# A change to a kernel

A Trainium2 kernel in raw Bass. Each change is traced through the code before it is run; then its result is given, and at the end why.

## The inputs

From the reference program:

~~~python
kernel_name = 'mk_gnn_resnorm_d2_gnn_r8_7613c3'
~~~

The reference program's inputs, by name, type and shape:

~~~text
x: float32 [12500, 32]
src: int32 [212500]
dst: int32 [212500]
edge_attr_32: float32 [212500, 32]
edge_type_86: int32 [212500]
L0_gnn_W1: float32 [96, 64]
L0_gnn_b1: float32 [64]
L0_gnn_W2: float32 [64, 32]
L0_gnn_b2: float32 [32]
L1_gnn_weight: float32 [16, 32, 32]
L1_gnn_w_comp: float32 [86, 16]
L1_gnn_self_loop_weight: float32 [32, 32]
L1_gnn_A1_w: float32 [32, 32]
L1_gnn_A1_b: float32 [32]
L1_gnn_A2_w: float32 [32, 32]
L1_gnn_A2_b: float32 [32]
L1_gnn_rel_emb: float32 [86, 32]
~~~

## The kernel

This version passes the check below. Parts that the changes do not touch are left out, as marked.

~~~python
from contextlib import ExitStack
import numpy as np
import concourse.bass as bass
from concourse import mybir
P = 128
N_NODES, N_EDGES = 12500, 212500
F = 32
HID = 64
BASES = 16
TYPE_ROWS = 96
STREAMS = 4
LEN = 512
TILES = LEN // P
SLOTS = STREAMS * TILES
STEPS = -(-N_EDGES // (STREAMS * LEN))
STEPS += -STEPS % 8
STREAM = STEPS * LEN
EDGES = STREAMS * STREAM
ROW = EDGES // P
NODE_COLS = -(-N_NODES // P)
NODES = P * NODE_COLS
CHUNK = 14
CHUNKS = NODE_COLS // CHUNK
GROUPS = [(a, min(a + 4, CHUNK)) for a in range(0, CHUNK, 4)]
SHIFT = 16384
SEARCH = 11
SEARCHES = (NODE_COLS + 1) // SEARCH
EARLY_COLS = 5 * SEARCH - 1
COUNTS_ALONE = 8
HALVES = [(0, 1024), (1024, ROW)]
PARTS = 3
KCH = BASES // 4
BIG = 3.0e38
EPS = 1e-5
PRE = 8
AHEAD = 4
HOT = 3
HOTS = (2, 3, 3, 3)
EARLY1 = 2
EARLY_TILES = EARLY1 * SLOTS - 4
FIRST_HOT1 = 6
LAST_HOT1 = STEPS - 2
FEW_HOT = STEPS - 5
PIECES = {1: (2, 4), 2: (5, 8), 3: (7, 12)}
HOTS1 = (1,)
PIECES1 = {1: (0, 0, 6, 11, 11, 16, 21)}
PICK = 14
CLASSES = NODES // (PICK * P)
HOT_COLS = STEPS * HOT
CLASS_COLS = HOT_COLS + EARLY_TILES
C_BANK = [(2, 3, 6)[n % 3] for n in range(SLOTS - 1)] + [3]
C_FREE = [max(m for m in range(-SLOTS, n) if C_BANK[m % SLOTS] == C_BANK[n]) + 1 for n in range(SLOTS)]
G_BUFS = 8
BURST = 4
STEP_WORK = 26
PICK_WORK = PARTS * CLASSES
SLACK0 = 120
SLACK1 = 3
ZERO = 2 * ROW
N_ZERO = EDGES * F // (P * ZERO)
LATE = 2 * STREAMS * LEN + G_BUFS * LEN + 2 * STREAMS * LEN
LATE = max(LATE, ZERO + 3 * ROW + ROW + 1 + (NODE_COLS + 1) * P // 2)
fp32, fp16, bf16, i32 = mybir.dt.float32, mybir.dt.float16, mybir.dt.bfloat16, mybir.dt.int32
ALU = mybir.AluOpType
ACT = mybir.ActivationFunctionType
AX = mybir.AxisListType
def bc(ap, shape, axis):
    return ap.unsqueeze(axis).broadcast_to(shape)
class Step:
    def __init__(self, unroll, i, off):
        self.unroll, self.i, self.off = unroll, i, off
        self.known = isinstance(i, int)
        self.at = i * unroll + off
    def plus(self, n):
        return Step(self.unroll, self.i, self.off + n)
    def slot(self, n):
        return self.off % n
    def earlier(self, n):
        return self.i * (self.unroll // n) + self.off // n
    def exists(self):
        return not self.known or 0 <= self.at < STEPS
def hot_count(n):
    return HOTS[n % len(HOTS)] if n < FEW_HOT else 0
def hot_tiles(s):
    return hot_count(s.at) if s.known else HOTS[s.off % len(HOTS)]
def hot1_count(n):
    if not FIRST_HOT1 <= n < LAST_HOT1:
        return 0
    return HOTS1[n % len(HOTS1)] if n < FEW_HOT else 1
def hot1_before(n):
    return sum(hot1_count(m) for m in range(n))
def rows_gathered1(n):
    return SLOTS - (hot1_count(n) if n >= EARLY1 else min(EARLY_TILES - SLOTS * n, SLOTS))
def tiles_of_round(off):
    return off // len(HOTS) * sum(HOTS) + sum(HOTS[:off % len(HOTS)])
def tile_count(s, t):
    if s.known:
        return sum(hot_count(n) for n in range(s.at)) + t
    return s.i * tiles_of_round(s.unroll) + tiles_of_round(s.off) + t
def tile_slot(s, t):
    return (tile_count(s, t) if s.known else tiles_of_round(s.off) + t) % 2
def run_steps(eng, body, unroll, lead=1):
    for n in range(lead * unroll):
        body(Step(unroll, n // unroll, n % unroll))
    with eng.Fori(lead, STEPS // unroll - 1) as i:
        for off in range(unroll):
            body(Step(unroll, i, off))
    for off in range(unroll):
        body(Step(unroll, STEPS // unroll - 1, off))
def each_step(body, unroll):
    for n in range(STEPS):
        body(Step(unroll, n // unroll, n % unroll))
def build(nc, t):
    ctx = ExitStack()
    with ctx:
        def sb(name, shape, dt=fp32):
            return ctx.enter_context(nc.sbuf_tensor(name, shape, dt))
        def dram(name, shape, dt=fp32):
            return nc.dram_tensor(name, shape, dt, kind="Internal").ap()
        def sem(name):
            return ctx.enter_context(nc.semaphore(name))
# ... lines 122 to 131 left out
        onehot_dram = dram("onehot_dram", [STEPS * TYPE_ROWS, STREAMS * LEN], bf16)
        hot_dram = dram("hot_dram", [STEPS * P, max(HOTS1) * CLASSES * P], bf16)
        ident = sb("ident", [P, P])
        w1 = sb("w1", [P, 3, P])
# ... lines 136 to 197 left out
        class_id = sb("class_id", [P, CLASSES])
        lane_id = sb("lane_id", [P, PICK])
        lane = sb("lane", [P, CLASS_COLS])
        lane_hot = sb("lane_hot", [P, HOT, PICK])
        rows_in = sb("rows_in", [P, PRE * SLOTS * F])
        xg0 = rows_in[:, :].rearrange("p (u k f) -> p u k f", u=PRE, f=F)
# ... lines 204 to 206 left out
        def hot1(s):
            n = hot1_count(s.at)
            start = s.slot(2) * max(HOTS1) * CLASSES * P
            return hot1_room[:, start:start + n * CLASSES * P].rearrange("p (c t n) -> p c t n", c=CLASSES, t=n)
        ea = sb("ea", [P, 2, LEN])
# ... lines 212 to 226 left out
        at = [0]
        def part(n):
            at[0] += n
            return late[:, at[0] - n:at[0]]
# ... lines 231 to 237 left out
        at[0] = 0
# ... lines 239 to 244 left out
        at[0] = 0
        class_in = part(HOT * P).bitcast(fp16).rearrange("p (u t n) -> p u t n", u=2, t=HOT)
        picks = part(2 * PICK * F).rearrange("p (u f h) -> p u f h", u=2, h=PICK)
        half_hot = CLASSES * HOT * P // 2
        class_hot = [room[:, 0:half_hot].bitcast(bf16).rearrange("p (c t n) -> p c t n", t=HOT, c=CLASSES)
                     for room in (block_i.bitcast(fp32), lift)]
        x_parts = early[:, 0:PARTS * NODE_COLS * F // 2].bitcast(bf16).rearrange(
            "p (c q n) -> p c q n", c=CLASSES, q=PARTS)
        x_rest = node_b[:, :, :].rearrange("p t f -> p (t f)"), node_c[:, :, :].rearrange("p t f -> p (t f)")
        at[0] = 2 * STREAMS * LEN
        h_rest = part(2 * PICK * F).rearrange("p (k n) -> p k n", k=2)
        early_in = part(TILES * P).bitcast(fp16).rearrange("p (u j n) -> p u j n", u=2, j=TILES)
        early_hot = part(CLASSES * P).bitcast(bf16).rearrange("p (u c n) -> p u c n", u=2, c=CLASSES)
        early_picks = part(2 * PICK * F).rearrange("p (u f h) -> p u f h", u=2, h=PICK)
        at[0] = (2 * STREAMS + G_BUFS + 2 * STREAMS) * LEN
        h_low = part(NODE_COLS * F // 2).bitcast(bf16).rearrange("p (c n) -> p c n", c=CLASSES)
        picks1 = part(max(HOTS1) * PICK * F).rearrange("p (t f h) -> p t f h", f=F, h=PICK)
        h_high = x[:, :, :].rearrange("p t f -> p (t f)").bitcast(bf16).rearrange(
            "p (c q n) -> p c q n", c=CLASSES, q=2)
        h_parts = [h_high[:, :, 0, :], h_high[:, :, 1, :], h_low]
        x_cls = x[:, :, :].rearrange("p (c k) f -> p c k f", c=CLASSES)
        h_cls = h.rearrange("p (c k) f -> p c k f", c=CLASSES)
        def lanes_last(tile):
            return tile.rearrange("p (f k) -> p k f", f=F)
        comp = sb("comp", [P, 2, 2, LEN], bf16)
        query, score = (hid[:, 0, k, :] for k in range(2))
        weight = xt
        node_t = hid[:, 1, 1, :]
        psum = ctx.enter_context(nc.psum_tensor("psum", [P, 8, 512], fp32))
        bank = [psum[:, i, :] for i in range(8)]
        wmsg = bank[7]
        key = bank[0]
        hot_bank = [bank[6 + u][:, 0:PICK * F] for u in range(2)]
        hot_bank1 = [bank[5][:, 0:PICK * F]]
        def hot1_bank(s, t):
            return hot_bank1[t - hot1_count(s.at)]
        lane_v = lane[:, 0:HOT_COLS].rearrange("p (s t) -> p s t", t=HOT)
        early_bank = [bank[2 + u][:, 0:PICK * F] for u in range(2)]
        loaded = sem("loaded")
        heads_in = sem("heads_in")
        search_in = sem("search_in")
        edges_in = sem("edges_in")
        filled = sem("filled")
        zeroed = sem("zeroed")
        parted = sem("parted")
        prepared = sem("prepared")
        lifted = sem("lifted")
        below_ready = sem("below_ready")
        fetched = [sem(f"fetched{u}") for u in range(2)]
        dve_counted = sem("dve_counted")
        act_counted = sem("act_counted")
        rows_read = sem("rows_read")
        placed = sem("placed")
        x_spread = sem("x_spread")
        ends_in = sem("ends_in")
        ends_out = sem("ends_out")
        dve_done = sem("dve_done")
        rows_got = [sem(f"rows_got{c}") for c in range(CHUNKS)]
        border_in = [sem(f"border_in{n}") for n in range(2)]
        centred = sem("centred")
        squared = sem("squared")
# ... lines 306 to 340 left out
        comp_done = sem("comp_done")
        comp_ready = sem("comp_ready")
        rel_done = sem("rel_done")
        key_done = sem("key_done")
        query_ready = sem("query_ready")
        score_ready = sem("score_ready")
        sum_done = sem("sum_done")
# ... lines 348 to 368 left out
        hot1_done = sem("hot1_done")
        hot1_read = sem("hot1_read")
        hot1_ready = sem("hot1_ready")
        lane1_ready = sem("lane1_ready")
# ... lines 373 to 377 left out
        N_CONST = 16
        N_SEARCH = 8
        block = ctx.enter_context(nc.Block())
        def wait_count(eng, s, semaphore, count):
            if s.known and count <= 0:
                return
            eng.wait_ge(semaphore, count)
        def wait_in(eng, s, semaphores, each=16):
            wait_count(eng, s, semaphores[s.slot(len(semaphores))], (s.earlier(len(semaphores)) + 1) * each)
        def gathered0(s, use):
            hots = HOTS[s.slot(PRE) % len(HOTS)]
            return s.earlier(PRE) * 16 * (SLOTS - hots) + use * 16 * (SLOTS - hot_tiles(s))
        def hot(s):
            return not s.known or PRE <= s.at < STEPS
        def pe_picks(s):
            return hot(s) and hot_tiles(s) > 0
        def has_pick(s):
            return hot1_count(s.at) > 0
        def gathered1(s, use):
            past = sum(rows_gathered1(n) for n in range(s.slot(2), s.at, 2))
            return 16 * (past + use * rows_gathered1(s.at))
        def picked_early(s):
            return s.known and s.at < EARLY1
        def early_tiles(s):
            return min(EARLY_TILES - SLOTS * s.at, SLOTS)
        def wait_out(eng, s, semaphores, each=16):
            wait_count(eng, s, semaphores[s.slot(len(semaphores))], s.earlier(len(semaphores)) * each)
        def wait_step(eng, s, semaphore, each=1, lag=0, more=0):
            wait_count(eng, s, semaphore, (s.at - lag + 1) * each + more)
        found = [psum[:, 4 * u:4 * u + 4, :].rearrange("p b n -> p (b n)")[:, 0:ROW] for u in range(2)]
        rows_found = [psum[:, 4 * u + 3, 256:256 + NODE_COLS + 1] for u in range(2)]
# ... lines 409 to 425 left out
        def border_rows(eng, table, n):
            ends = table[EDGES - STREAMS:EDGES, 0:F]
            eng.dma_start(border[:, :, :], ends.partition_broadcast(P)).then_inc(border_in[n], 16)
        @block.sync
        def _(sp):
            def index_load0(s):
                if not s.known or s.at >= PRE:
                    wait_count(sp, s, gathered[0][s.slot(PRE)], gathered0(s, 0))
                sp.dma_start(src_idx[:, s.slot(PRE), :], idx_v[s.at]).then_inc(idx_in[0][s.slot(PRE)], 16)
# ... lines 435 to 445 left out
            sp.dma_start(class_id[:, :], t["class_id"]).then_inc(hot_in, 16)
            sp.dma_start(lane_id[:, :], t["lane_id"]).then_inc(hot_in, 16)
            sp.dma_start(prev_i, t["prev_rows"]).then_inc(edges_in, 16)
            sp.dma_start(type_i, t["type_rows"]).then_inc(edges_in, 16)
            for tile, name in ((row_id, "row_id"),
                               (ident, "ident"), (w1, "w1"), (w2, "w2"), (b1, "b1"), (a1w, "a1w"),
                               (a1b, "a1b"), (a2w, "a2w"), (self_w, "self_w"), (basis, "basis"),
                               (ones_blk, "ones_blk"), (sel_f, "sel"), (x, "x_nodes")):
                every = tuple(slice(None) for _ in tile.shape)
                sp.dma_start(tile[every], t[name]).then_inc(loaded, 16)
            sp.dma_start(b2[:, :], t["b2"].partition_broadcast(P)).then_inc(loaded, 16)
            sp.dma_start(a2b[:, :], t["a2b"].partition_broadcast(P)).then_inc(loaded, 16)
            sp.dma_start(rel[:, :], t["rel"]).then_inc(loaded, 16)
            sp.wait_ge(filled, 1)
            flat = spread[0:EDGES, :].rearrange("e f -> (e f)").rearrange("(k p n) -> k p n", p=P, n=ZERO)
            for k in range(N_ZERO):
                sp.dma_start(flat[k], zero).then_inc(zeroed, 16)
            sp.wait_ge(prepared, 2)
            sp.dma_start(keep_dram.rearrange("(p n) -> p n", p=P), keep_b).then_inc(prepared, 16)
            sp.dma_start(type_dram.rearrange("(p n) -> p n", p=P), type_b).then_inc(prepared, 16)
            sp.wait_ge(prepared, 2 + 32)
            def class_load(s):
                wait_step(sp, s, hot_built, lag=2)
                sp.dma_start(class_in[:, s.slot(2)].rearrange("p t n -> p (t n)"),
                             class_v[s.at].partition_broadcast(P)).then_inc(classes_in[s.slot(2)], 16)
            def hot_save(s):
                wait_step(sp, s, hot_built)
                n = max(HOTS1)
                sp.dma_start(hot_v[s.at][:, 0:n * CLASSES * P].rearrange("p (c t n) -> p c t n", c=CLASSES, t=n),
                             class_hot[s.slot(2)][:, :, HOT - n:HOT, :]).then_inc(hot_saved[s.slot(2)], 16)
            def hot_load(s):
                wait_count(sp, s, hot1_done, hot1_before(s.at - 1))
                sp.dma_start(hot1(s).rearrange("p c t n -> p (c t n)"),
                             hot_v[s.at][:, 0:hot1_count(s.at) * CLASSES * P]).then_inc(hot1_in[s.slot(2)], 16)
            def types_load(s):
                wait_step(sp, s, onehot_ready, lag=2)
                sp.dma_start(types[0:TYPE_ROWS, s.slot(2)], type_v[s.at].partition_broadcast(TYPE_ROWS)).then_inc(types_in[s.slot(2)], 16)
            def onehot_save(s):
                wait_step(sp, s, onehot_ready)
                sp.dma_start(onehot_v[s.at].rearrange("p (g n) -> p g n", g=STREAMS), onehot[0:TYPE_ROWS, s.slot(2)]
                             ).then_inc(onehot_out[s.slot(2)], 16)
            def onehot_load(s):
                wait_step(sp, s, comp_done, lag=2)
                wait_step(sp, s, rel_done, lag=2)
                sp.dma_start(onehot[0:TYPE_ROWS, s.slot(2)], onehot_v[s.at].rearrange("p (g n) -> p g n", g=STREAMS)
                             ).then_inc(onehot_in[s.slot(2)], 16)
            def keep_load(n, s):
                wait_step(sp, s, scanned[n], lag=4)
                for g in range(STREAMS):
                    sp.dma_start(keep[F * g:F * g + F, s.slot(4), :],
                                 keep_v[s.at][g].partition_broadcast(F)).then_inc(keep_in[n][s.slot(4)], 16)
            sp.wait_ge(zeroed, 16 * N_ZERO)
            sp.wait_ge(class_ready, 1)
            sp.dma_start(class_dram.rearrange("(p n) -> p n", p=P), class_no[:, 0:HOT_COLS]).then_inc(class_out, 16)
            sp.dma_start(early_dram.rearrange("(p n) -> p n", p=P), class_no[:, HOT_COLS:CLASS_COLS]
# ... lines 501 to 513 left out
            def loads0(s):
# ... lines 515 to 518 left out
                sp.dma_start(sp_in[:, s.slot(2)], spread_v[s.at]).then_inc(spread_in[0][s.slot(2)], 16)
                wait_step(sp, s, hid_done, each=2, lag=2)
                sp.dma_start(ea[:, s.slot(2), :], ea_v[s.at]).then_inc(ea_in[s.slot(2)], 16)
                keep_load(0, s)
# ... lines 523 to 538 left out
            def early_load(q):
                sp.dma_start(early_in[:, q % 2].rearrange("p j n -> p (j n)"), early_v[q].partition_broadcast(P)
                             ).then_inc(early_loaded[q % 2], 16)
# ... lines 542 to 563 left out
            def x4_load(s):
                u = s.slot(2)
                wait_in(sp, s, xs_out)
                wait_step(sp, s, prod_ready, each=SLOTS, lag=2)
                for k in range(4):
                    sp.dma_start(x4[F * k:F * k + F, u, :, :], xs_dram[u].rearrange("(g f) n -> f g n", f=F)
                                 ).then_inc(x4_in[u], 16)
# ... lines 571 to 599 left out
        def _(pool):
            calls = [0]
            def gather(out, table, index, done):
                calls[0] += 1
                pool.indirect_dma_start(out=out, out_offset=None, in_=table,
                                        in_offset=bass.IndirectOffsetOnAxis(ap=index, axis=0)).then_inc(done, 16)
            def scatter(table, index, rows_, done):
                calls[0] += 1
                pool.indirect_dma_start(out=table, out_offset=bass.IndirectOffsetOnAxis(ap=index, axis=0),
                                        in_=rows_, in_offset=None).then_inc(done, 16)
            def after_search(call, first_call, first_col):
                col = first_col + (call - first_call) * 9 // 10
                if call % BURST == 0 and 0 <= col <= NODE_COLS:
                    pool.wait_ge(fetched[col % 2], 2 * (col // 2 + 1))
# ... lines 614 to 632 left out
            def gathers0(s):
                wait_in(pool, s, idx_in[0])
                wait_step(pool, s, x_turned[0], lag=PRE)
                for k in range(SLOTS - hot_tiles(s)):
                    if s.at >= PRE:
                        after_work(s.at, k)
                    else:
                        after_search(calls[0], 40, 0)
                    gather(xg0[:, s.slot(PRE), k, :], t["x_dram"], src_idx[:, s.slot(PRE), k:k + 1],
                           gathered[0][s.slot(PRE)])
# ... lines 643 to 672 left out
            def gathers1(s):
                wait_count(pool, s, idx_in[1][s.slot(2)], (s.earlier(2) + s.slot(2)) * 16)
                wait_step(pool, s, x_turned[1], lag=2)
                wait_step(pool, s, src_copied, lag=2)
                for k in range(SLOTS - hot1_count(s.at)):
                    if k in (BURST, 2 * BURST, 3 * BURST) and s.at >= 3:
                        pool.wait_ge(coef_done, SLOTS * (s.at - 3) + 10 + k - SLACK1)
                    gather(xg1[:, s.slot(2), k, :], h_dram, src_idx[:, s.slot(2), k:k + 1],
                           gathered[1][s.slot(2)])
# ... lines 682 to 696 left out
        def _(act):
# ... lines 698 to 706 left out
            def store(n, s, tile, view):
                wait_step(act, s, o_ready[n])
                act.dma_start(view[s.at], tile).then_inc(stored[n][s.slot(len(stored[n]))], 16)
            def start_flags(s):
                wait_in(act, s, keep_in[0], 16 * STREAMS)
                wait_step(act, s, scanned[0], lag=2)
                act.activation(fresh[:, s.slot(2), :], keep[:, s.slot(4), :], ACT.Identity, bias=minus_big[:, 0:1],
                               scale=BIG).then_inc(fresh_ready, 1)
            act.wait_ge(filled, 2)
            def one_hot(s):
                u = s.slot(2)
                wait_in(act, s, types_in)
                act.activation(gap[0:TYPE_ROWS, u], types[0:TYPE_ROWS, u], ACT.Square, bias=row_id[0:TYPE_ROWS, 0:1],
                               scale=-1.0).then_inc(type_gap, 1)
                wait_step(act, s, type_gap)
                wait_out(act, s, onehot_out)
                act.activation(onehot[0:TYPE_ROWS, u], gap[0:TYPE_ROWS, u], ACT.Relu, bias=1.0, scale=-1.0
                               ).then_inc(onehot_ready, 1)
            def step0(s):
                u = s.slot(2)
                start_flags(s)
                wait_step(act, s, x_turned[0])
                wait_step(act, s, hid_done, each=2, lag=2)
                act.copy(xt[:, u, :], bank[0][:, :]).then_inc(x_ready[0], 1)
                for q in range(2):
                    wait_step(act, s, hid_done, each=2, more=q - 1)
                    wait_step(act, s, v_done, lag=2)
                    act.activation(hid[:, u, q, :], bank[2 + q][:, :], ACT.Relu,
# ... lines 735 to 743 left out
            def layer_norm(n):
                act.wait_ge(centred, n + 1)
                act.activation(node_c[:, :, :], node_b[:, :, :], ACT.Square).then_inc(squared, 1)
                act.wait_ge(var_ready, n + 1)
                act.activation(stat_b[:, :], stat_a[:, :], ACT.Sqrt, bias=eps[:, 0:1],
                               scale=1.0 / F).then_inc(dev_ready, 1)
            def turned_copy(n):
                act.wait_ge(turned, n + 1)
                if n > 0:
                    act.wait_ge(mapped, n)
                whole = P * sum(b - a == 4 for a, b in GROUPS)
                rest_rows = F * (CHUNK % 4)
                act.copy(node_t[:, 0:whole], bank[6][:, 0:whole])
                act.copy(node_t[0:rest_rows, whole:whole + P],
                         bank[6][0:rest_rows, whole:whole + P]).then_inc(turned_sb, 1)
# ... lines 759 to 761 left out
            def comp_copies(s):
                wait_step(act, s, comp_done)
                for q in range(2):
                    act.copy(comp[:, s.slot(2), q, :], bank[q][:, :]).then_inc(comp_ready, 1)
            def x_copy(s):
                wait_step(act, s, x_turned[1])
                wait_step(act, s, key_done, lag=2)
                wait_out(act, s, xs_out)
                act.copy(xs[:, s.slot(2), :], bank[0][:, :]).then_inc(x_ready[1], 1)
                wait_step(act, s, x_ready[1])
                wait_out(act, s, x4_in, each=64)
                act.dma_start(xs_dram[s.slot(2)], xs[:, s.slot(2), :]).then_inc(xs_out[s.slot(2)], 16)
            def attend(s):
                wait_step(act, s, sum_done)
                act.activation(weight[:, s.slot(2), :], bank[1][:, :], ACT.Tanh, scale=float(F) ** -0.5
                               ).then_inc(weight_ready, 1)
            def src_copy(s):
                if picked_early(s):
                    act.wait_ge(early_ready, SLOTS * s.at + early_tiles(s))
                if not picked_early(s) or s.at == 1:
                    wait_count(act, s, gathered[1][s.slot(2)], gathered1(s, 1))
                if has_pick(s):
                    wait_count(act, s, hot1_ready, hot1_before(s.at + 1))
                wait_out(act, s, stored[1])
                act.copy(out1[s.slot(4)][:, :, F:2 * F], xg1[:, s.slot(2), :, :]).then_inc(src_copied, 1)
            def finish(s):
                wait_step(act, s, o_turned[1])
                act.copy(out1[s.slot(4)][:, :, 0:F], bank[4][:, :].rearrange("p (k f) -> p k f", f=F)
                         ).then_inc(o_ready[1], 1)
                store(1, s, out1[s.slot(4)], sum_v)
            def step1(s):
                ahead, behind = s.plus(1), s.plus(-1)
                attend(s)
                if ahead.exists():
                    comp_copies(ahead)
                if ahead.exists() and not picked_early(ahead):
                    x_copy(ahead)
                    src_copy(ahead)
                if behind.exists():
                    finish(behind)
# ... lines 802 to 815 left out
        def _(dve):
            done = [0]
            def link(ins):
                done[0] += 1
                ins.then_inc(dve_done, 1)
                dve.wait_ge(dve_done, done[0])
# ... lines 822 to 833 left out
            def count(k):
                for q, (a, b) in enumerate(HALVES):
                    dve.wait_ge(fetched[0], 2 * (k // 2) + q + 1)
                    if k > 0:
                        dve.wait_ge(dve_counted, 2 * (k // 2) + q - 1)
                    dve.tensor_scalar(counted[:, 0, a:b], found[0][:, a:b], node_less[:, k:k + 1], None,
                                      ALU.is_lt, ALU.add, accum_out=inside[:, q, k:k + 1]
                                      ).then_inc(dve_counted, 1)
            def table_row(edge, out, a, b):
                link(dve.tensor_scalar(out, edge, float(STREAMS), None, ALU.mult))
                for g in range(1, STREAMS):
                    link(dve.tensor_scalar(past[:, a:b], edge, float(g * STREAM), float(1 - EDGES), ALU.is_ge,
                                           ALU.mult))
                    link(dve.tensor_tensor(out, out, past[:, a:b], ALU.add))
            def place_nodes(a, b):
# ... lines 849 to 855 left out
                for u, cols in enumerate((even, odd)):
                    dve.tensor_scalar(rows_below[:, cols], rows_found[u][:, cols], -1.0, 0.0, ALU.add,
                                      ALU.max).then_inc(rows_read, 1)
                link(dve.tensor_tensor(inside[:, 0, new], inside[:, 0, new], inside[:, 1, new], ALU.add))
                link(dve.tensor_scalar(inside[:, 0, odd], inside[:, 0, odd], 0.5, 0.5 * ROW, ALU.mult, ALU.add))
# ... lines 861 to 871 left out
            def find_classes():
                dve.wait_ge(hot_in, 64)
                link(dve.tensor_copy(hot_f, hot_i))
                link(dve.tensor_scalar(div_i, hot_f, 0.5, 1.0 / PICK, ALU.add, ALU.mult))
                link(dve.tensor_copy(div_f, div_i))
                link(dve.scalar_tensor_tensor(over, div_f, float(PICK), hot_f, ALU.mult, ALU.is_gt))
                link(dve.tensor_tensor(div_f, div_f, over, ALU.subtract))
                link(dve.tensor_copy(class_no, div_f[:, 0:CLASS_COLS]))
                dve.scalar_tensor_tensor(lane[:, :], div_f[:, CLASS_COLS:], -float(PICK), hot_f[:, CLASS_COLS:],
                                         ALU.mult, ALU.add).then_inc(class_ready, 1)
            def split(c, n):
                if n == 0:
                    link(dve.tensor_copy(lanes_last(x_parts[:, c, 0, :]), x_cls[:, c, :, :]))
                elif n == 1:
                    link(dve.tensor_tensor(lanes_last(x_rest[0]), x_cls[:, c, :, :],
                                           lanes_last(x_parts[:, c, 0, :]), ALU.subtract))
                elif n == 2:
                    link(dve.tensor_copy(x_parts[:, c, 1, :], x_rest[0]))
                elif n == 3:
                    link(dve.tensor_tensor(x_rest[1], x_rest[0], x_parts[:, c, 1, :], ALU.subtract))
                else:
                    dve.tensor_copy(x_parts[:, c, 2, :], x_rest[1]).then_inc(parts_ready, 1)
            def build_hot(s, a=0, b=CLASSES):
                u = s.slot(2)
                if a == 0:
                    wait_count(dve, s, classes_in[u], (s.earlier(2) + 1) * 16)
                    wait_count(dve, s, hot_done, tile_count(s.plus(-1), 0))
                    wait_count(dve, s, hot_saved[u], s.earlier(2) * 16)
                tiles = slice(HOT - max(hot_tiles(s), 1), HOT)
                for c in range(a, b):
                    last_ = dve.tensor_scalar(class_hot[u][:, c, tiles, :], class_in[:, u, tiles, :],
                                              class_id[:, c:c + 1], None, ALU.is_equal)
                if b == CLASSES:
                    last_.then_inc(hot_built, 1)
            def find_lanes(s):
                size = [P, hot_tiles(s), PICK]
                lanes = lane_v[:, s.at, HOT - hot_tiles(s):HOT]
                dve.tensor_tensor(lane_hot[:, 0:hot_tiles(s), :], bc(lane_id[:, :], size, 1), bc(lanes, size, 2),
                                  ALU.is_equal).then_inc(lane_ready, 1)
            def pick_tile(s, t):
                size = [P, F, PICK]
                u = tile_slot(s, t)
                wait_step(dve, s, lane_ready)
                wait_count(dve, s, hot_done, tile_count(s, t) + 1)
                wait_count(dve, s, hot_ready, tile_count(s, t) - 1)
                dve.tensor_tensor(picks[:, u], hot_bank[u].rearrange("p (f h) -> p f h", f=F),
                                  bc(lane_hot[:, t, :], size, 1), ALU.mult).then_inc(hot_read, 1)
                wait_count(dve, s, hot_read, tile_count(s, t) + 1)
                dve.tensor_reduce(xg0[:, s.slot(PRE), SLOTS - hot_tiles(s) + t, :],
                                  picks[:, u], AX.X, ALU.add).then_inc(hot_ready, 1)
            def count_and(k):
                count(k)
                n = k // 2 - COUNTS_ALONE
                if n == 0:
                    dve.wait_ge(loaded, 16 * N_CONST)
                if 0 <= n < 5 * CLASSES:
                    split(n // 5, n % 5)
                elif 5 * CLASSES <= n < 6 * CLASSES:
                    build_hot(Step(PRE, 0, 0), n - 5 * CLASSES, n - 5 * CLASSES + 1)
# ... lines 931 to 958 left out
            begin, end = first[:, 0:NODE_COLS], first[:, 1:NODE_COLS + 1]
            link(dve.tensor_scalar(last[:, :], end, -1.0, 0.0, ALU.add, ALU.max))
            table_row(last[:, :], place[:, :], 0, NODE_COLS)
            link(dve.tensor_copy(last_i[:, :], place[:, :]))
# ... lines 963 to 984 left out
            def before(s, tile, start=0.0):
                u = s.slot(2)
                return start if s.known and s.at == 0 else tile[:, 1 - u, LEN - 1:LEN]
            def spread_scan(n, s, b):
                wait_in(dve, s, keep_in[n], 16 * STREAMS)
                wait_step(dve, s, s_turned[n])
                if n == 0:
                    wait_step(dve, s, d_ready[0], lag=1)
                dve.tensor_tensor_scan(dt_[:, s.slot(2), :], keep[:, s.slot(4), :], bank[b][:, :],
                                       before(s, dt_), ALU.mult, ALU.add).then_inc(d_ready[n], 1)
            def step0(s):
                u = s.slot(2)
                wait_step(dve, s, hid_done, each=2, lag=2)
                spread_scan(0, s, 1)
                if hot(s.plus(3)):
# ... lines 1000 to 1008 left out
                dve.tensor_tensor_scan(scan[:, u, :], fresh[:, u, :], bank[4][:, :], before(s, scan, -BIG),
                                       ALU.add, ALU.max).then_inc(scanned[0], 1)
                if pe_picks(n):
                    for t in range(1, hot_tiles(n)):
# ... lines 1013 to 1029 left out
            def build_early(n):
                u, q = n % 2, n // TILES
                dve.wait_ge(early_loaded[q % 2], 16 * (q // 2 + 1))
                if n >= 2:
                    dve.wait_ge(early_done, n - 1)
                for c in range(CLASSES):
                    last_ = dve.tensor_scalar(early_hot[:, u, c, :], early_in[:, q % 2, n % TILES, :],
                                              class_id[:, c:c + 1], None, ALU.is_equal)
                last_.then_inc(early_built, 1)
# ... lines 1039 to 1041 left out
            for c in range(CHUNKS):
# ... lines 1043 to 1045 left out
                for g in range(1, STREAMS):
                    link(dve.tensor_tensor(node_b[:, :, :], bc(border[:, g - 1, :], shape, 1),
                                           bc(no_cross[:, g, cols], shape, 2), ALU.add))
                    link(dve.tensor_tensor(v, v, node_b[:, :, :], ALU.max))
                link(dve.tensor_tensor(v, v, bc(b2[:, :], shape, 1), ALU.add))
                link(dve.tensor_tensor(v, v, bc(no_edge[:, cols], shape, 2), ALU.add))
                link(dve.tensor_tensor(v, v, x[:, cols, :], ALU.max))
                link(dve.tensor_tensor(node_a[:, :, :], v, x[:, cols, :], ALU.add))
                layer_norm(c, h[:, cols, :])
# ... lines 1055 to 1064 left out
            def find_query(s):
                wait_step(dve, s, d_ready[1])
                wait_step(dve, s, rel_done)
                dve.tensor_tensor(query, dt_[:, s.slot(2), :], bank[5][:, :], ALU.add).then_inc(query_ready, 1)
            def find_score(s):
                wait_step(dve, s, query_ready)
                wait_step(dve, s, key_done)
                dve.scalar_tensor_tensor(score, key, a1b[:, 0:1], query, ALU.add, ALU.mult
                                         ).then_inc(score_ready, 1)
            def product(s, n):
                k, g = divmod(n, STREAMS)
                wait_step(dve, s, coef_done, each=SLOTS, more=n - SLOTS + 1)
                if g == 0:
                    wait_step(dve, s, msg_done, each=KCH, more=k - 3 - G_BUFS // STREAMS)
                if n == 0:
                    wait_in(dve, s, x4_in, 64)
                dve.tensor_tensor(prod[:, n % G_BUFS, :], x4[:, s.slot(2), g, :],
                                  bank[C_BANK[n]][:, :], ALU.mult).then_inc(prod_ready, 1)
            def weigh(s):
                wait_step(dve, s, msg_done, each=KCH)
                wait_step(dve, s, weight_ready)
                dve.scalar_tensor_tensor(wmsg, weight[:, s.slot(2), :], 0.0, bank[7][:, :], ALU.max, ALU.mult
                                         ).then_inc(wmsg_ready, 1)
            def sum_scan(s):
                wait_step(dve, s, wmsg_ready)
                dve.tensor_tensor_scan(scan[:, s.slot(2), :], keep[:, s.slot(4), :], wmsg, before(s, scan),
                                       ALU.mult, ALU.add).then_inc(scanned[1], 1)
            def find_lane(s):
                n = hot1_count(s.at)
                size = [P, n, PICK]
                dve.tensor_tensor(lane_hot[:, 0:n, :], bc(lane_id[:, :], size, 1),
                                  bc(lane_v[:, s.at, HOT - n:HOT], size, 2), ALU.is_equal).then_inc(lane1_ready, 1)
            def mask_hot(s, t):
                size = [P, F, PICK]
                wait_step(dve, s, lane1_ready, more=-FIRST_HOT1)
                wait_count(dve, s, hot1_done, hot1_before(s.at) + t + 1)
                dve.tensor_tensor(picks1[:, t], hot1_bank(s, t).rearrange("p (f h) -> p f h", f=F),
                                  bc(lane_hot[:, t, :], size, 1), ALU.mult).then_inc(hot1_read, 1)
            def add_hot(s, t):
                wait_count(dve, s, hot1_read, hot1_before(s.at) + t + 1)
                dve.tensor_reduce(xg1[:, s.slot(2), SLOTS - hot1_count(s.at) + t, :], picks1[:, t], AX.X,
                                  ALU.add).then_inc(hot1_ready, 1)
            def products(s, a, b):
                for n in range(a, b):
                    product(s, n)
            def step1(s):
                behind, ahead, later = s.plus(-1), s.plus(1), s.plus(2)
                for t in range(hot1_count(ahead.at)):
                    mask_hot(ahead, t)
                product(s, 0)
                for t in range(hot1_count(ahead.at)):
                    add_hot(ahead, t)
                products(s, 1, 5)
# ... lines 1118 to 1134 left out
            def pick_early(n):
                u, size = n % 2, [P, F, PICK]
                link(dve.tensor_tensor(lane_hot[:, u:u + 1, :], bc(lane_id[:, :], [P, 1, PICK], 1),
                                       bc(lane[:, HOT_COLS + n:HOT_COLS + n + 1], [P, 1, PICK], 2), ALU.is_equal))
                dve.wait_ge(early_done, n + 1)
                if n >= 2:
                    dve.wait_ge(early_ready, n - 1)
                dve.tensor_tensor(early_picks[:, u], early_bank[u].rearrange("p (f h) -> p f h", f=F),
                                  bc(lane_hot[:, u, :], size, 1), ALU.mult).then_inc(early_read, 1)
                dve.wait_ge(early_read, n + 1)
                dve.tensor_reduce(xg1[:, n // SLOTS, n % SLOTS, :], early_picks[:, u],
                                  AX.X, ALU.add).then_inc(early_ready, 1)
# ... lines 1147 to 1157 left out
            for c in range(CHUNKS):
# ... lines 1159 to 1171 left out
                link(dve.scalar_tensor_tensor(node_a[:, :, :], node_b[:, :, :], 0.0, h[:, cols, :],
                                              ALU.max, ALU.add))
                layer_norm(CHUNKS + c, v)
        @block.tensor
        def _(pe):
# ... lines 1177 to 1196 left out
            def spread_turn(n, s, b):
                wait_in(pe, s, spread_in[n])
                out = bank[b][:, :].rearrange("p (n j) -> p j n", j=TILES)
                for j in range(TILES):
                    last_ = pe.transpose(out[:, j, :], sp_in[:, s.slot(2), j * STREAMS:(j + 1) * STREAMS, :],
                                         ident[:, :])
                last_.then_inc(s_turned[n], 1)
            def scan_turn(n, s, b):
                wait_step(pe, s, scanned[n])
                wait_step(pe, s, o_ready[n], lag=1)
                src = scan[:, s.slot(2), :].rearrange("p (n j) -> p j n", j=TILES)
                for j in range(TILES):
                    last_ = pe.transpose(bank[b][:, P * j:P * j + P], src[:, j, :], ident[:, :])
                last_.then_inc(o_turned[n], 1)
# ... lines 1211 to 1225 left out
            def source_turn0(s):
                wait_count(pe, s, gathered[0][s.slot(PRE)], gathered0(s, 1))
                if s.exists():
                    wait_count(pe, s, hot_ready, tile_count(s, hot_tiles(s)))
                wait_step(pe, s, x_ready[0], lag=1)
                out = bank[0][:, :].rearrange("p (n j) -> p j n", j=TILES)
                for j in range(TILES):
                    last_ = pe.transpose(out[:, j, :], xg0[:, s.slot(PRE), j * STREAMS:(j + 1) * STREAMS, :],
                                         ident[:, :])
                last_.then_inc(x_turned[0], 1)
            def step0(s):
# ... lines 1237 to 1245 left out
                wait_in(pe, s, ea_in)
                wait_step(pe, s, relu_done, each=2, lag=1)
                for k, rhs in enumerate((xt, ea, dt_)):
                    if rhs is dt_:
# ... lines 1250 to 1259 left out
                for q in range(2):
                    wait_step(pe, s, relu_done, each=2, more=q - 1)
                    last_ = pe.matmul(bank[4][HID * q:HID * q + HID, :], w2[:, q, :], hid[:, u, q, :],
                                      start=True, stop=True, tile_position=(0, HID * q))
# ... lines 1264 to 1280 left out
                pe.wait_ge(turned_sb, n + 1)
                for k, (a, b) in enumerate(GROUPS):
                    m = F * (b - a)
                    last_ = pe.matmul(bank[7][:, F * a:F * b], node_t[0:m, P * k:P * k + P],
                                      weights[0:m, 0:m], start=True, stop=True)
                last_.then_inc(mapped, 1)
            for c in range(CHUNKS):
                pe.wait_ge(node_ready, c + 1)
                if c > 0:
                    pe.wait_ge(y_ready, c)
                node_map(c, h[:, c * CHUNK:(c + 1) * CHUNK, :], a2w)
            def coef(s, n):
                k, g = divmod(n, STREAMS)
                wait_step(pe, s, prod_ready, each=SLOTS, lag=1, more=C_FREE[n])
                pe.matmul(bank[C_BANK[n]][:, :], sel[:, (g % 2) * KCH + k, :], comp[:, s.slot(2), g // 2, :],
                          start=True, stop=True).then_inc(coef_done, 1)
            def messages(s, k):
                wait_step(pe, s, prod_ready, each=SLOTS, more=(k + 1) * STREAMS - SLOTS)
                if k == 0:
                    wait_step(pe, s, scanned[1], lag=1)
                for g in range(STREAMS):
                    last_ = pe.matmul(bank[7][F * g:F * g + F, :], basis[:, k, :],
                                      prod[:, (k * STREAMS + g) % G_BUFS, :], start=k == 0, stop=k == KCH - 1,
                                      tile_position=(0, F * g))
                last_.then_inc(msg_done, 1)
            def score_sum(s):
                wait_step(pe, s, score_ready)
                pe.matmul(bank[1][:, :], ones_blk[:, :], score, start=True, stop=True).then_inc(sum_done, 1)
            def compose(s):
                wait_in(pe, s, onehot_in)
                wait_step(pe, s, score_ready, lag=1)
                wait_step(pe, s, weight_ready, lag=1)
                for g in range(STREAMS):
                    o = 64 * (g % 2)
                    last_ = pe.matmul(bank[g // 2][o:o + 64, :], comp_lhs[0:TYPE_ROWS, :], onehot[0:TYPE_ROWS, s.slot(2), g, :],
                                      start=True, stop=True, tile_position=(0, o))
                last_.then_inc(comp_done, 1)
            def relate(s):
                wait_in(pe, s, onehot_in)
                wait_step(pe, s, query_ready, lag=1)
                if has_pick(s):
                    wait_count(pe, s, hot1_read, hot1_before(s.at + 1))
                for q in range(PARTS):
                    for g in range(STREAMS):
                        last_ = pe.matmul(bank[5][F * g:F * g + F, :], rel_parts[0:TYPE_ROWS, q, 0:F],
                                          onehot[0:TYPE_ROWS, s.slot(2), g, :], start=q == 0, stop=q == PARTS - 1,
                                          tile_position=(0, F * g))
                last_.then_inc(rel_done, 1)
            def source_turn(s):
                if picked_early(s):
                    pe.wait_ge(early_ready, SLOTS * s.at + early_tiles(s))
                if not picked_early(s) or s.at == 1:
                    wait_count(pe, s, gathered[1][s.slot(2)], gathered1(s, 1))
                if has_pick(s):
                    wait_count(pe, s, hot1_ready, hot1_before(s.at + 1))
                if picked_early(s):
                    wait_step(pe, s, x_ready[1], lag=1)
                else:
                    wait_step(pe, s, comp_ready, each=2, more=-1)
                out = bank[0][:, :].rearrange("p (n j) -> p j n", j=TILES)
                for j in range(TILES):
                    last_ = pe.transpose(out[:, j, :], xg1[:, s.slot(2), j * STREAMS:(j + 1) * STREAMS, :],
                                         ident[:, :])
                last_.then_inc(x_turned[1], 1)
            def hot_rows(s, piece):
                each = CLASSES * PARTS
                a, b = PIECES1[hot1_count(s.at)][piece:piece + 2]
                for n in range(a, b):
                    t, rest = divmod(n, each)
                    if n == 0:
                        wait_in_hot = (s.earlier(2) - FIRST_HOT1 // 2 + 1) * 16
                        wait_count(pe, s, hot1_in[s.slot(2)], wait_in_hot)
                    if rest == 0:
                        wait_step(pe, s, query_ready, lag=1)
                    c, q = divmod(rest, PARTS)
                    last_ = pe.matmul(hot1_bank(s, t), hot1(s)[:, c, t, :], h_parts[q][:, c, :],
                                      start=rest == 0, stop=rest == each - 1)
                    if rest == each - 1:
                        last_.then_inc(hot1_done, 1)
            def find_key(s):
                wait_step(pe, s, x_ready[1])
                pe.matmul(key, a1w[:, :], xs[:, s.slot(2), :], start=True, stop=True).then_inc(key_done, 1)
            def coefs(s, a, b):
                for n in range(a, b):
                    coef(s, n)
            def step1(s):
                behind, ahead, later = s.plus(-1), s.plus(1), s.plus(2)
                more, pick = ahead.exists(), has_pick(later)
                turns_last = s.known and s.at == STEPS - 2
                turn = more and not turns_last and not picked_early(ahead)
                coefs(s, 0, 2)
                score_sum(s)
                coef(s, 2)
                if behind.exists():
                    messages(behind, KCH - 1)
                coef(s, 3)
                if more:
                    compose(ahead)
                coef(s, 4)
                if more:
                    wait_step(pe, s, o_ready[1], lag=2)
                    spread_turn(1, ahead, 4)
# ... lines 1383 to 1398 left out
                if more and not turns_last:
                    if picked_early(ahead):
                        pe.wait_ge(comp_ready, 2 * (ahead.at + 1))
                    find_key(ahead)
                if pick:
# ... lines 1404 to 1420 left out
            def pick_early(n):
                u = n % 2
                pe.wait_ge(early_built, n + 1)
                if n == 0:
                    pe.wait_ge(h_parts_ready, CLASSES)
                if n >= 2:
                    pe.wait_ge(early_read, n - 1)
                for k in range(CLASSES * PARTS):
                    c, q = divmod(k, PARTS)
                    last_ = pe.matmul(early_bank[u], early_hot[:, u, c, :], h_parts[q][:, c, :],
                                      start=k == 0, stop=k == CLASSES * PARTS - 1)
                last_.then_inc(early_done, 1)
# ... lines 1433 to 1440 left out
            compose(first_step)
            pe.wait_ge(comp_ready, 2)
            find_key(first_step)
            spread_turn(1, first_step, 4)
# ... lines 1445 to 1453 left out
def _blocks(a, n):
    r, c = a.shape
    out = np.zeros((n * r, n * c), a.dtype)
    for i in range(n):
        out[i * r:(i + 1) * r, i * c:(i + 1) * c] = a
    return out
def kernel(x, src, dst, edge_attr_32, edge_type_86, L0_gnn_W1, L0_gnn_b1, L0_gnn_W2, L0_gnn_b2,
# ... lines 1461 to 1492 left out
    arrays = {
# ... lines 1494 to 1501 left out
        "step_98": np.tile(nodes[:, 0], (P, 1)),
        "minus_col": np.tile(-np.arange(NODE_COLS + 1, dtype=f32), (P, 1)),
# ... lines 1504 to 1508 left out
        "lane_id": np.tile(np.arange(PICK, dtype=f32), (P, 1)),
# ... lines 1510 to 1513 left out
        "b1": np.tile(np.asarray(L0_gnn_b1), 2).reshape(P, 1),
        "b2": np.asarray(L0_gnn_b2),
        "a1w": _blocks(np.asarray(L1_gnn_A1_w).T, 4),
        "a1b": np.tile(np.asarray(L1_gnn_A1_b), 4).reshape(P, 1),
# ... lines 1518 to 1532 left out
    t = {k: nc.dram_tensor("in_" + k, a.shape, mybir.dt.from_np(a.dtype), kind="ExternalInput").ap()
         for k, a in arrays.items()}
    t["out"] = nc.dram_tensor("out", (N_NODES, F), fp32, kind="ExternalOutput").ap()
# ... lines 1536 to 1539 left out
~~~

## The check

Each version is built for the chip and then run in the instruction-level simulator with its race detector on. The run must end, and the outputs must be finite and agree with the reference within bounds. A version can fail by a data race, a semaphore race, a deadlock, NaN or inf, wrong values, a read of memory that it has not written, or a refusal by the build. The simulator fills memory that was never written with NaN and refuses most reads of bytes that still belong to an earlier tile.

## Change 1, to the kernel above

~~~diff
--- before.py
+++ after.py
@@ -42,8 +42,8 @@
 LAST_HOT1 = STEPS - 2
 FEW_HOT = STEPS - 5
 PIECES = {1: (2, 4), 2: (5, 8), 3: (7, 12)}
-HOTS1 = (1,)
-PIECES1 = {1: (0, 0, 6, 11, 11, 16, 21)}
+HOTS1 = (1, 1, 1, 2)
+PIECES1 = {1: (0, 0, 6, 11, 11, 16, 21), 2: (0, 7, 14, 21, 28, 35, 42)}
 PICK = 14
 CLASSES = NODES // (PICK * P)
 HOT_COLS = STEPS * HOT
@@ -275,7 +275,7 @@
         wmsg = bank[7]
         key = bank[0]
         hot_bank = [bank[6 + u][:, 0:PICK * F] for u in range(2)]
-        hot_bank1 = [bank[5][:, 0:PICK * F]]
+        hot_bank1 = [bank[b][:, 0:PICK * F] for b in (1, 5)]
         def hot1_bank(s, t):
             return hot_bank1[t - hot1_count(s.at)]
         lane_v = lane[:, 0:HOT_COLS].rearrange("p (s t) -> p s t", t=HOT)
@@ -470,7 +470,7 @@
                              class_v[s.at].partition_broadcast(P)).then_inc(classes_in[s.slot(2)], 16)
             def hot_save(s):
                 wait_step(sp, s, hot_built)
-                n = max(HOTS1)
+                n = max(hot1_count(s.at), 1)
                 sp.dma_start(hot_v[s.at][:, 0:n * CLASSES * P].rearrange("p (c t n) -> p c t n", c=CLASSES, t=n),
                              class_hot[s.slot(2)][:, :, HOT - n:HOT, :]).then_inc(hot_saved[s.slot(2)], 16)
             def hot_load(s):
@@ -1305,6 +1305,8 @@
                 last_.then_inc(msg_done, 1)
             def score_sum(s):
                 wait_step(pe, s, score_ready)
+                if hot1_count(s.at + 1) == 2:
+                    wait_count(pe, s, hot1_read, hot1_before(s.at + 1) + 1)
                 pe.matmul(bank[1][:, :], ones_blk[:, :], score, start=True, stop=True).then_inc(sum_done, 1)
             def compose(s):
                 wait_in(pe, s, onehot_in)
@@ -1352,6 +1354,7 @@
                         wait_count(pe, s, hot1_in[s.slot(2)], wait_in_hot)
                     if rest == 0:
                         wait_step(pe, s, query_ready, lag=1)
+                        wait_step(pe, s, comp_ready, each=2, lag=1)
                     c, q = divmod(rest, PARTS)
                     last_ = pe.matmul(hot1_bank(s, t), hot1(s)[:, c, t, :], h_parts[q][:, c, :],
                                       start=rest == 0, stop=rest == each - 1)
~~~

### Trace

1. Hunks in order.
 - `HOTS1`/`PIECES1`: layer 1 takes two picked tiles on steps with n % 4 == 3, in 42 matmuls over six pieces. This alters `hot_dram`, `hot1`, `picks1` and the `hot1_before` totals from `hot1_before(8)` on.
 - `hot_bank1`: banks 1 and 5 instead of bank 5.
 - `hot_save`: the width becomes the step's own count, at least 1.
 - `score_sum`: a wait on `hot1_read` before bank 1 is written.
 - `hot_rows`: a wait on `comp_ready` at each tile's first matmul.

2. Counts. STEPS = 104, CLASSES = 7, FIRST_HOT1 = 6, FEW_HOT = 99 and LAST_HOT1 = 102. Step 6 has 1, step 7 has 2, steps 8 to 10 have 1 and step 11 has 2. Step 95 has 2. Steps 99 to 101 have 1, because n < FEW_HOT fails; step 102 has 0. `hot1_before(7)` = 1 and `hot1_before(8)` = 3. One tile needs 7 * 3 = 21 matmuls and two need 42, so both tuples end correctly and leave no gap.

3. Are two tiles ever built for layer 0 to save? On n % 4 == 3, `HOTS` gives 3, so `build_hot` fills tiles 0 to 2 and `HOT - 2:HOT` is valid. At steps 99 and above it builds one tile and one is saved. `max(HOTS1)` would have saved an unbuilt tile there and packed single-tile steps at the wrong stride. The new `(c t n)` width, 7 * 128 or 14 * 128, matches `hot_load` and `hot1`. The DRAM row holds 14 * 128, so the layout closes.

4. Can `hot_save` evaluate `hot1_count(s.at)`? With a known step, yes. Inside `Fori`, `hot1_count` would be called with a loop expression, which it first compares in a Python `if`. `index_load0` guards `not s.known`, which suggests that the queue may use `run_steps`; the call is in or near `loads0`, left out. `hot_load` on the same queue already requires a known step. This remains a build risk without a printed deciding call.

5. Room. `picks1` grows from 448 to 896 words, starting at 12288 + 1568 = 13856 and ending at 14752. LATE is 3328 + 4992 + 1664 + 1 + 6336 = 16321, so it fits. `hot1` needs 2 * 2 * 896 bf16 = 7168 bytes per partition; the allocation of `hot1_room` is left out. Growth is 3584 bytes and no total can be formed.

6. Bank choice. For count 1, `t - 1` = -1 selects bank 5. For count 2, t = 0 selects bank 1 and t = 1 bank 5. Each tile is 448 fp32, inside one 2 KiB bank. The two groups sit in different banks, so the clearing by a group's first matmul, which the Trainium skill's PSUM page limits to one bank, does not touch the other group.

7. Bank 1 before the pick, for later = 7 at step 5. `comp_ready` must reach (7 - 1 + 1) * 2 = 14, so both copies of step 6 have finished reading banks 0 and 1. `compose(6)` had itself waited for `weight_ready` of step 5, so the tanh read is over. Entry closes on `wait_step(pe, s, comp_ready, each=2, lag=1)`.

8. Bank 1 after the pick. At step 6 the vector engine runs `mask_hot(7, 0)` after `hot1_done` >= 2 and raises `hot1_read` to 2. `score_sum(6)` sees `hot1_count(7) == 2` and waits for `hot1_before(7) + 1` = 2, so it cannot overwrite unread data. Bank 5 is guarded by `relate(7)`, which waits for 3. At step 94 the same holds for 95.

9. Does the new wait form a cycle? `score_sum(6)` needs the mask at the very start of vector step 6, whose matmuls were issued in tensor step 5. It needs no later work. The `comp_ready` wait needs activation's `comp_copies(6)`, after `attend(5)`, whose sum was issued earlier. Piece 0 now holds 7 matmuls and waits for `query_ready` of step 6, where it was empty. The visible `if pick:` follows `find_key`, but the remaining order in `step1` is left out, so an early stall cannot be excluded or shown.

10. Consumers. Step 7 gathers slots 0 to 13; `add_hot` writes 14 and 15. `gathered1` uses 16 * 14, and `source_turn` and `src_copy` wait for `hot1_ready` >= 3. `picks1[:, t]` is separate per tile. `find_lane` uses two of three lane slots. `hot_load(9)` waits for `hot1_before(8)` = 3 before reusing slot 1. These close.

11. The printed orderings are complete. The riskiest new access is the pick into bank 1, closed by `comp_ready` on entry and `hot1_read` in `score_sum`. Two residual risks come first in rank: a loop-valued step in `hot_save` at build, then piece 0 stalling. Neither is established, so the forecast is a pass with moderate confidence.

Verdict before the run: it passes the check (chance of passing: 60 in 100).

### Result

The version passed the check. It also gave the right result on a Trainium2 chip.

## Why change 1 passed

A near version failed with a data race:

~~~text
PsumBankConflict: PSUM bank conflict (core 0): PE WRITE(psum) and the earlier DVE READ(psum) both use PSUM bank 1, partitions 0-31, and nothing orders them: the earlier instruction is DVE instruction #2373 and engine PE is only synchronized with DVE instructions through #2372.
Prior Instruction I-25569 : DVE TensorTensor wait:S[hot1_done]>=2 out=[dt.float32@late_set+13856:[[16321, 128], [1, 448]]] in=[dt.float32@psum_set+512:[[4096, 128], [1, 448]], dt.float32@lane_hot_set:[[42, 128], [0, 32], [1, 14]]] op=AluOpType.mult  update:S[hot1_read]++1
[cut]
~~~

From that version to this one:

~~~diff
--- before.py
+++ after.py
@@ -1306,4 +1306,6 @@
             def score_sum(s):
                 wait_step(pe, s, score_ready)
+                if hot1_count(s.at + 1) == 2:
+                    wait_count(pe, s, hot1_read, hot1_before(s.at + 1) + 1)
                 pe.matmul(bank[1][:, :], ones_blk[:, :], score, start=True, stop=True).then_inc(sum_done, 1)
             def compose(s):
~~~

The tightest place is PSUM bank 1, which `compose` and `score_sum` already write and which gains another user. The first tile's 21 matmuls are issued into bank 1 two steps before a two-tile step; one step before it the vector engine reads the bank in `mask_hot`, and `score_sum` then writes the whole bank.

For step 7, `hot1_before(7)` = 1, so `mask_hot(7, 0)` waits for `hot1_done` >= 2 and its end raises `hot1_read` to 2. At step 6 `score_sum` finds `hot1_count(7) == 2` and waits for `hot1_before(7) + 1` = 2 before `pe.matmul(bank[1][:, :], ...)`.

The near version differs only by lacking that wait. Its message names a DVE TensorTensor that waits for `hot1_done`>=2, reads 448 columns at `psum_set+512` (bank 1) and updates `hot1_read`: `mask_hot(7, 0)`. Without that wait PE was ordered only through the DVE instruction before it. The printed part does not name the PE write; `score_sum` is likely.

Entry to bank 1 is kept by `wait_step(pe, s, comp_ready, each=2, lag=1)`, and bank 5 by the `hot1_read` wait in `relate`. The rule comes from the message and the PSUM page: two engines must not be in one bank and quadrant at once.

The trace in hindsight. Step 8 decided it: the wait in `score_sum` covers the bank 1 read, value 2 at step 6, as the near version's message bears out. Step 7 closes the entry.

Step 2's counts (1, 3), step 5's 13856 and 14752 and LATE 16321 recount; the message also prints 13856 and 16321.

Steps 4 and 9 left doubts resting on left-out lines: a loop-valued step in `hot_save`, and an early stall in piece 0. The pass and the chip result settle both: the build accepted the save and the run ended. Step 5's unformed room total is settled the same way.

To carry over. When a PSUM bank gains another user, check both handovers: the new writer against the old readers, and the old writer against the new reader, with the semaphore value worked out for the first step that uses it.
